# A change to a kernel

A Trainium2 kernel in raw Bass. Each change is traced through the code before it is run; then its result is given, and at the end why.

## The inputs

From the reference program:

~~~python
kernel_name = 'mk_recurrent_d4_jaxref_r8_e7e8e3'
~~~

The reference program's inputs, by name, type and shape:

~~~text
L0_attn_x: float32 [1, 2048, 128]
L0_attn_w_q: float32 [128, 1024]
L0_attn_w_kv: float32 [128, 2048]
L0_attn_w_out: float32 [1024, 128]
L0_ffn_w_gate: int32 [384, 128]
L0_ffn_w_up: int32 [384, 128]
L0_ffn_w_down: int32 [128, 384]
L1_attn_Wq: float32 [256, 128]
L1_attn_Wkv_down: float32 [64, 128]
L1_attn_Wk_up: float32 [256, 64]
L1_attn_Wv_up: float32 [256, 64]
L1_attn_Wo: float32 [128, 256]
L1_ffn_wqkv: float32 [2, 128, 1536]
L1_ffn_q_scale: float32 [2, 64]
L1_ffn_k_scale: float32 [2, 64]
L1_ffn_wo: float32 [2, 512, 128]
L1_ffn_ln_g: float32 [2, 128]
L1_ffn_ln_b: float32 [2, 128]
L1_ffn_w1: float32 [2, 128, 682]
L1_ffn_b1: float32 [2, 682]
L1_ffn_w2: float32 [2, 341, 128]
L1_ffn_b2: float32 [2, 128]
L2_attn_rby: float32 [3]
L2_attn_Wq: float32 [128, 128]
L2_attn_bq: float32 [128]
L2_attn_Wk: float32 [128, 128]
L2_attn_bk: float32 [128]
L2_attn_Wv: float32 [128, 128]
L2_attn_bv: float32 [128]
L2_attn_Wo: float32 [128, 128]
L2_attn_bo: float32 [128]
L2_attn_ln_gamma: float32 [128]
L2_attn_ln_beta: float32 [128]
L2_ffn_w1_w: float32 [512, 128]
L2_ffn_w1_s: float32 [512]
L2_ffn_w2_w: float32 [512, 128]
L2_ffn_w2_s: float32 [512]
L2_ffn_h1_w: float32 [512, 512]
L2_ffn_h1_s: float32 [512]
L2_ffn_h2_w: float32 [512, 512]
L2_ffn_h2_s: float32 [512]
L2_ffn_w3_w: float32 [128, 512]
L2_ffn_w3_s: float32 [128]
L3_attn_lnq_s: float32 [128]
L3_attn_lnq_b: float32 [128]
L3_attn_Wq: float32 [128, 1024]
L3_attn_bq: float32 [1024]
L3_attn_lnk_s: float32 [128]
L3_attn_lnk_b: float32 [128]
L3_attn_Wk: float32 [128, 1024]
L3_attn_bk: float32 [1024]
L3_attn_lnv_s: float32 [128]
L3_attn_lnv_b: float32 [128]
L3_attn_Wv: float32 [128, 1024]
L3_attn_bv: float32 [1024]
L3_attn_Wo: float32 [1024, 128]
L3_attn_bo: float32 [128]
L3_attn_lnm_s: float32 [128]
L3_attn_lnm_b: float32 [128]
L3_attn_W1: float32 [128, 256]
L3_attn_b1: float32 [256]
L3_attn_W2: float32 [256, 128]
L3_attn_b2: float32 [128]
L3_ffn_gamma_x: float32 [128]
L3_ffn_gamma_slot: float32 [128]
L3_ffn_slot_embeds: float32 [8, 64, 128]
L3_ffn_w1: float32 [128, 512]
L3_ffn_w2: float32 [512, 128]
~~~

## The kernel

This version passes the check below. Parts that the changes do not touch are left out, as marked.

~~~python
from contextlib import ExitStack
import numpy as np
import concourse.bass as bass
from concourse import mybir
F32 = mybir.dt.float32
F32R = mybir.dt.float32r
BF16 = mybir.dt.bfloat16
I32 = mybir.dt.int32
ACT = mybir.ActivationFunctionType
ALU = mybir.AluOpType
AX = mybir.AxisListType
P = 128
# ... lines 13 to 15 left out
BANK = 512
KC = 512
NEG = -1.0e30
# ... lines 19 to 46 left out
        self.all = ctx.enter_context(nc.psum_tensor("banks", [P, 8 * BANK], F32))
# ... lines 48 to 57 left out
    def bank(self, i):
        return self.all[:, i * BANK:(i + 1) * BANK]
# ... lines 60 to 87 left out
    def __init__(self, core, ctx, name, n=NT):
# ... lines 89 to 118 left out
class Turn:
    def __init__(self, core, name):
        self.core = core
        self.turned, self.copied = core.sems(name + "_turned", name + "_copied")
    def tensor(self, pe, src, made):
        for b in range(4):
            ps = self.core.bank(b % 2)
# ... lines 126 to 128 left out
            for j in range(4):
                m = pe.e.transpose(ps[:, j * P:(j + 1) * P], src[:, 4 * b + j, :], self.core.ident[:, :])
# ... lines 131 to 135 left out
def norm_layer(core, layer, ahead=None):
# ... lines 137 to 196 left out
                pe.wait_ge(up_made, 3 * c + 3)
                if c >= 2:
                    pe.wait_ge(gate_made, c - 1)
                for q in range(4):
                    for j in range(3):
                        m = pe.e.matmul(y[:, q * P:(q + 1) * P], h[:, c % 2, j, q * P:(q + 1) * P], w[2][:, j * P:(j + 1) * P], start=j == 0, stop=j == 2)
                m.then_inc(down_made, 1)
        def scalar(act):
            for c in range(4):
                for j in range(3):
                    n = 3 * c + j
                    act.wait_ge(two_made, n + 1)
                    if n >= 2:
                        act.wait_ge(up_made, n - 1)
                    act.e.activation(g[n % 2][:, :], core.bank(2 * (n % 2)), ACT.Silu).then_inc(silu_made, 1)
                act.wait_ge(down_made, c + 1)
                y = core.bank(4 + c % 2).rearrange("p (q d) -> p q d", q=4)
                act.e.activation(core.GATE[:, 4 * c:4 * c + 4, :], y, ACT.Silu).then_inc(gate_made, 1)
        def vector(dve):
            dve.wait_ge(loaded, 48)
            for i in range(3):
                dve.e.tensor_scalar(w[i][:, :], raw[i][:, :], 1.0 / 127.0, None, ALU.mult).then_inc(dequantized, 1)
            for c in range(4):
                for j in range(3):
                    n = 3 * c + j
                    dve.wait_ge(silu_made, n + 1)
                    if c >= 2:
                        dve.wait_ge(down_made, c - 1)
                    dve.e.tensor_tensor(h[:, c % 2, j, :], g[n % 2][:, :], core.bank(2 * (n % 2) + 1), ALU.mult).then_inc(up_made, 1)
        pe, dve, act, pool, sp = core.engines()
        sync(sp)
        tensor(pe)
        scalar(act)
        vector(dve)
        core.end()
# ... lines 232 to 237 stand in the diff
    def __init__(self, core, ctx, name, heads, hd, causal=False, last_key_mask=False, scale=1.0):
        self.core, self.nc = core, core.nc
        self.ctx, self.name = ctx, name
        self.hd, self.scale = hd, scale
        self.G = G = 4 if hd == 8 else 2
        self.wide = hd == 64
        self.pairs = G // 2
        self.M = 64 if hd == 64 else 32
        self.groups = heads // G
        self.causal, self.last_key_mask = causal, last_key_mask
        self.V = [self.sb(f"V{d}", [P, NT, G, self.M]) for d in range(2)]
        self.W = [self.sb(f"weights{i}", [P, 2, BANK]) for i in range(self.NW)]
        self.raw = [self.sb(f"raw{i}", [P, BANK]) for i in range(2)]
        self.rec = [self.sb(f"rec{i}", [P, G, 4]) for i in range(2)]
        self.part = [self.sb(f"part{i}", [P, self.pairs, 4, 4, 2]) for i in range(3)]
        self.negmax = [self.sb(f"negmax{i}", [P, 4, P], F32R) for i in range(2)]
        self.identr = self.sb("identr", [P, P], F32R)
        self.outputs()
    def outputs(self):
        self.Wo = [self.sb(f"Wo{d}", [P, D]) for d in range(2)]
    def sb(self, n, s, d=F32):
        return self.ctx.enter_context(self.nc.sbuf_tensor(self.name + "_" + n, s, d))
    def pieces(self, n):
        g, ch = self.chunk[n][0:2]
        return [("piece", n, pr, j, p) for j in range(4) for p in range(ch + 1 if self.causal else 4) for pr in reversed(range(self.pairs))]
    def tables(self):
        self.chunk, self.step = [], []
        for g in range(self.groups):
            order = list(range(4))
            for ch in order[::-1] if self.causal and g % 2 else order:
                steps = (4 * ch + 4 if self.causal else NT) * self.pairs
                self.chunk.append((g, ch, steps, len(self.step)))
                self.step += [(len(self.chunk) - 1, i) for i in range(steps)]
    def first(self, n):
        return 0 if n < 0 else self.chunk[n][3] if n < len(self.chunk) else len(self.step)
    def after(self, n):
        soon = sum(c[2] for c in self.chunk[n + 1:n + 3]) < 12
        return [(6, ("den", n)), (6 if soon else 8, ("join", n, 0)), (8 if soon else 10, ("join", n, 1))]
    def plan(self):
        self.tables()
        chunks, steps = len(self.chunk), len(self.step)
        products = lambda g, which, b: [("straight", which, g, b)]
        low = lambda its: [("low",) + it[1:] for it in its if it[0] == "straight"]
        eager = lambda its: [x for it in its for x in [it] + (low([it]) if self.EAGER else [])]
        whole = lambda g, which, b: [(part, which, g, b) for part in ("straight", "high", "low")]
        items = self.items = [("fetch", 0), ("arrive", 0)] + whole(0, 1, self.chunk[0][1])
        for b in range(5):
            if b < 4:
                items += whole(0, 0, b) + [("v", 0, b)]
            items += [it for it in self.pieces(0) if it[4] == b - 1]
        items += [("max", 0)] + whole(0, 1, self.chunk[1][1]) + [("shift", 0)]
        self.prologue = len(items)
        items += [("score", x) for x in range(self.LEAD)]
        ahead, asked, todo = [], [(n, products(self.chunk[n][0], 1, self.chunk[n][1])) for n in range(2, chunks)], [(n, self.pieces(n)) for n in range(1, chunks)]
        units, shifts, carried = [], [], []
        made = {(0, 0, b): -9 for b in range(4)}
        made[1, 0, self.chunk[0][1]] = made[1, 0, self.chunk[1][1]] = -9
        arrived = {0}
        share = lambda count, left: -(-count // max(1, left // 2))
        for x in range(0, steps, 2):
            n, k = self.step[x]
            g = self.chunk[n][0]
            ys, ps, mid, turns = [], [], [], []
            start = self.first(4 * g)
            if x == start + 10 and g + 1 < self.groups:
                items.append(("fetch", g + 1))
                ahead = [("arrive", g + 1)] + [u for b in range(4) for u in products(g + 1, 0, b)] + [("v", g + 1, b) for b in range(4)]
            if ahead and x >= start + 12:
                until = self.first(4 * g + (2 if self.causal and g % 2 else 3)) - 4
                take = share(len(ahead), until - x)
                for it in ahead[:take]:
                    if it[0] == "arrive":
                        arrived.add(it[1])
                        items.append(it)
                    else:
                        ys.append(it)
                ahead = ahead[take:]
            left = [(m, it) for m, its in asked for it in its if x >= self.first(m - 3) and self.chunk[m][0] in arrived]
            if left:
                take = max(share(sum(1 for m, it in left if m <= m0), self.first(m0 - 1) - 4 - self.LEAD - x) for m0 in {m for m, it in left})
                for m, it in left[:take]:
                    ys.append(it)
                    next(its for m1, its in asked if m1 == m).remove(it)
                asked = [a for a in asked if a[1]]
            for it in low(ys):
                made[it[1], it[2], it[3]] = x + (0 if self.EAGER else 2)
            left = [(m, it) for m, its in todo for it in its if m <= n + 2]
            if left:
                take = max(share(sum(1 for m, it in left if m <= m0), self.first(m0) - 2 - self.LEAD - x) for m0 in {m for m, it in left})
                for m, it in left[:take]:
                    gm, chm = self.chunk[m][0:2]
                    if any(made.get(key, x) >= x for key in ((1, gm, chm), (0, gm, it[4]))):
                        break
                    its = next(its for m1, its in todo if m1 == m)
                    its.remove(it)
                    ps.append(it)
                    if not its:
                        ps.append(("max", m))
                        shifts.append((m, x))
                todo = [a for a in todo if a[1]]
            while shifts and shifts[0][1] < x and x >= self.first(shifts[0][0] - 1) - 2 - self.LEAD:
                turns.append(("shift", shifts.pop(0)[0]))
            early = [it for it in turns if x >= self.first(it[1]) - self.LEAD]
            turns = [it for it in turns if it not in early]
            while units and units[0][0] <= x:
                it = units.pop(0)[1]
                (ys if it[0] in self.FREED else mid).append(it)
            items += early + [("high",) + it[1:] for it in carried]
            half = -(-len(ps) // 2)
            soon = x + self.LEAD
            assert soon >= steps or ("shift", self.step[soon][0]) in items, (x, self.step[soon])
            one, two = ([("score", soon)], [("score", soon + 1)]) if soon < steps else ([], [])
            if self.APART:
                cut = len(ys) // 2
                items += one + ps[:half] + carried + turns + eager(ys[:cut][:-1]) + [("values", x)] + mid + eager(ys[:cut][-1:])
# ... lines 353 to 359 stand in the diff
        items += carried + [it for at, it in units]
        self.number()
    def number(self):
        self.y, self.yfree, self.ybank, self.yprev = {}, [], [], []
        self.no, self.mx, self.fetched, self.former = {}, {}, {}, {}
        self.qplace, self.qlast, self.pair, self.held = {}, {}, {}, {}
        freed, parts = {"act": 0, "dve": 0}, {"straight": 0, "low": 0}
        user, stages, round = {}, [], []
        mx = joins = 0
        self.sixth = None
        for n, c in enumerate(self.chunk):
            self.qplace[c[0], c[1]] = n % self.NQ
            self.qlast[c[0], c[1]] = self.first(n - self.NQ + 1) if n >= self.NQ else 0
        for at, it in enumerate(self.items):
            kind = it[0]
            if kind in self.FREED:
                who = self.FREED[kind]
                freed[who] += 1
                bank = 7 - len(self.ybank) % 2 if at < self.prologue else 7
                self.y[it] = len(self.yfree)
                self.yfree.append((who, freed[who]))
                self.yprev.append(user.get(bank))
                user[bank] = self.y[it]
                self.ybank.append(bank)
                if bank == 6:
                    self.sixth = self.y[it]
            if kind in ("score", "piece"):
                self.pair[it] = len(round) % 3
                self.held[it] = round[-3] if len(round) > 2 else None
                round.append(it)
            if kind in parts:
                parts[kind] += 1
                self.no[it] = parts[kind]
            if kind == "straight":
                self.former[it] = stages[-4] if len(stages) > 3 else None
# ... lines 395 to 404 left out
        for it, i in self.mx.items():
            self.pieced[it[1]] = i + 1
        self.count_sums()
    def count_sums(self):
        pass
    def ybanked(self, it):
        return self.core.bank(self.ybank[self.y[it]])
# ... lines 412 to 414 left out
    def columns(self, n):
        return (n % self.NQ) * BANK
# ... lines 417 to 422 left out
    def diagonal(self, n, kt):
        d = kt - 4 * self.chunk[n][1]
        return d if self.causal and d >= 0 else None
    def half(self, x):
        n, i = self.step[x]
        kt, pr = i // self.pairs, i % self.pairs
        return n, kt, pr, (self.diagonal(n, kt) or 0) * P
# ... lines 430 to 434 left out
    def take(self, pe, it):
        if self.yprev[self.y[it]] is not None:
            self.yread(pe, self.yprev[self.y[it]])
        return self.ybanked(it)
    def yread(self, q, u):
        who, count = self.yfree[u]
        q.wait_ge(self.y_act if who == "act" else self.y_dve, count)
    def grab(self, pe, it):
        held = self.held[it]
        if held is not None:
# ... lines 445 to 449 left out
    def have(self, q, key):
        self.yread(q, self.y[("straight",) + key])
    def sync(self, sp):
        self.total, self.due = [0, 0], {}
        for it in self.items:
            if it[0] == "fetch":
                g = it[1]
                made, a, d = self.fetched[g]
                sp.wait_ge(self.y_made, made)
                sp.wait_ge(self.y_act, a)
                sp.wait_ge(self.y_dve, d)
                load = Loads(sp.e, self.loaded[g % 2])
                self.load(load, g % 2, g)
                self.total[g % 2] += load.n
                self.due[g] = self.total[g % 2]
        for d in range(2):
            sp.wait_ge(self.loaded[d], self.total[d])
    def tensor(self, pe):
        for it in self.items:
            kind = it[0]
            if kind == "score":
                self.score(pe, it)
            elif kind == "values":
                self.weighted(pe, it[1])
            elif kind == "piece":
                self.piece(pe, it)
            elif kind == "shift":
                self.turn(pe, it)
            elif kind == "straight":
                self.product(pe, it)
            elif kind == "v":
                self.vproduct(pe, it)
            elif kind == "den":
                self.denominators(pe, it)
            elif kind == "back":
# ... lines 485 to 494 stand in the diff
    def product(self, pe, it):
        part, which, g, b = it
        w, src, K, rows = self.proj(g % 2, which)
        Y = self.take(pe, it)
        pe.e.matmul(Y[0:rows, :], w[0:K, 0:rows], src[0:K, b * BANK:(b + 1) * BANK], start=True, stop=True).then_inc(self.y_made, 1)
    def vproduct(self, pe, it):
        g, b = it[1:]
        src, K = self.vsrc()
        Y = self.take(pe, it)
        n = self.G * self.hd
        for j in range(4):
            kt = 4 * b + j
            mm = pe.e.matmul(Y[:, j * P:j * P + n], src[0:K, kt * P:(kt + 1) * P], self.Wv[g % 2][0:K, 0:n], start=True, stop=True)
        mm.then_inc(self.y_made, 1)
    def piece(self, pe, it):
        n, pr, j, p = it[1:]
        g, ch = self.chunk[n][0:2]
        self.have(pe, (0, g, p))
        self.have(pe, (1, g, ch))
        banks = self.grab(pe, it)
        a = self.columns(n) + j * P
        on = self.causal and p == ch
        wide = (j + 1) * P if on else KC
        for x in range(2):
            q, k = self.band(g, 2 * pr + x)
            mm = pe.e.matmul(banks[:, x, 0:wide], q[:, a:a + P], k[:, p * KC:p * KC + wide], start=True, stop=not (on or self.cut(n, j, p)))
        for x in range(2):
            if on:
                mm = pe.e.matmul(banks[:, x, j * P:wide], self.core.identb[:, :], self.maskq[:, :], start=False, stop=True)
            elif self.cut(n, j, p):
                for y in range(2):
                    mm = pe.e.matmul(banks[:, x, KC - P:KC], self.core.identb[:, :], self.lastq[:, y, :], start=False, stop=y == 1)
        mm.then_inc(self.mx_made, 1)
    def cut(self, n, j, p):
        return self.last_key_mask and self.chunk[n][1] == 0 and j == 0 and p == 3
    def turn(self, pe, it):
        n = it[1]
        Y = self.take(pe, it)
# ... lines 533 to 536 left out
    def score(self, pe, it):
        n, kt, pr, c = self.half(it[1])
        g, ch = self.chunk[n][0:2]
        self.yread(pe, self.y["shift", n])
        self.have(pe, (0, g, kt // 4))
        S = self.grab(pe, it)
        kk = slice(kt * P, (kt + 1) * P)
        on = self.diagonal(n, kt) is not None
        cut = self.last_key_mask and ch == 0 and kt == NT - 1
        terms = self.terms(n, pr)
# ... lines 547 to 556 left out
    def outrows(self, h, kt):
        return slice(h * self.M, (h + 1) * self.M)
    def weighted(self, pe, x):
        n, kt, pr, c = self.half(x)
        g, k = self.chunk[n][0], self.step[x][1]
        O, tiles = self.core.bank(6), self.chunk[n][2] // self.pairs
        starts = 2 if self.hd == 32 else 1
        pe.wait_ge(self.exped, x + 1)
        if x == 0 and self.sixth is not None:
            self.yread(pe, self.sixth)
        if k == 0:
            pe.wait_ge(self.raw_made, n)
        self.yread(pe, self.y["v", g, kt // 4])
        for y in range(2):
            h = 2 * pr + y
            r = self.outrows(h, kt)
            mm = pe.e.matmul(O[r, c:BANK], self.V[g % 2][:, kt, h, :], self.W[x % self.NW][:, y, c:BANK], start=kt < starts, stop=kt >= tiles - starts)
        mm.then_inc(self.pv, 1)
    def join(self, pe, it):
        n, h = it[1:]
        Y = self.take(pe, it)
        pe.wait_ge(self.raw_made, n + 1)
        r = slice(64 * h, 64 * h + 64)
        for j in range(4):
            mm = pe.e.matmul(Y[:, j * P:(j + 1) * P], self.raw[n % 2][r, j * P:(j + 1) * P], self.Wo[self.chunk[n][0] % 2][r, :], start=True, stop=True)
        mm.then_inc(self.y_made, 1)
    def scalar(self, act):
        for it in self.items:
# ... lines 585 to 587 left out
            elif kind == "values":
                n, k = self.step[it[1]]
                if k == self.chunk[n][2] - 1:
# ... lines 591 to 612 left out
    def high_act(self, act, it):
        pass
# ... lines 615 to 620 left out
    def divide(self, act, it):
        pass
    def shift_act(self, act, it):
        pass
    def back_act(self, act, it):
        pass
    def prepare_act(self, act, g):
        pass
    def exponential(self, act, it):
        x = it[1]
        c = self.half(x)[3]
        act.wait_ge(self.s_made, x + 1)
        if x >= self.NW:
            act.wait_ge(self.pv, x - self.NW + 1)
            self.weights_summed(act, x - self.NW)
        act.e.activation(self.W[x % self.NW][:, :, c:BANK], self.banks(it)[:, :, c:BANK], ACT.Exp, scale=self.scale).then_inc(self.exped, 1)
    def weights_summed(self, act, x):
        pass
    def vector(self, dve):
        for it in self.items:
            kind = it[0]
            if kind == "piece":
                n, pr, j, p = it[1:]
                i = self.mx[it]
                wide = (j + 1) * P if self.causal and p == self.chunk[n][1] else KC
                dve.wait_ge(self.mx_made, i + 1)
                dve.e.tensor_reduce(self.part[n % 3][:, pr, j, p, :], self.banks(it)[:, :, 0:wide], AX.X, ALU.max).then_inc(self.mx_read, 1)
# ... lines 648 to 663 left out
    def most(self, dve, n):
        w = self.chunk[n][1] + 1 if self.causal else 4
# ... lines 666 to 673 left out
    def invert(self, dve, it):
        pass
    def merge(self, dve, it):
        pass
    def low_dve(self, dve, it):
        pass
    def pair_dve(self, dve, x):
        pass
    def shift_dve(self, dve, it):
        pass
    def prepare_dve(self, dve, g):
        pass
    def gpsimd(self, pool):
        pass
# ... lines 688 to 701 left out
    def once_more(self, dve, act, pool, sp):
        pass
# ... lines 704 to 714 left out
class SummedAttention(Attention):
    NW = 6
    def __init__(self, core, ctx, name, heads, hd, **more):
        super().__init__(core, ctx, name, heads, hd, **more)
        self.wsum = [self.sb(f"wsum{i}", [P, 2, BANK]) for i in range(2)]
        self.two = [self.sb(f"two{i}", [P, 2, BANK]) for i in range(2)]
        self.divided = [self.sb(f"divided{i}", [P, 4, P]) for i in range(2)]
        self.ones32, self.sums = self.sb("ones32", [P, 32]), self.sb("sums", [P, 8, 32])
    def rows(self, h):
        return slice(64 * h, 64 * h + 64)
    def denominators(self, pe, it):
        n = it[1]
        Y = self.take(pe, it)
# ... lines 728 to 732 left out
    def invert(self, dve, it):
# ... lines 734 to 737 left out
        self.yread(dve, self.y[it])
        if n >= 2:
            self.yread(dve, self.y["join", n - 2, 1])
# ... lines 741 to 750 left out
    def merged_in(self, pool, it):
        n, h = it[1:]
        acc = self.core.SACC[:, 4 * self.chunk[n][1]:4 * self.chunk[n][1] + 4, :]
        self.yread(pool, self.y[it])
        pool.wait_ge(self.merged, self.no[it] - 1)
        pool.e.tensor_tensor(acc, acc, self.divided[h][:, :, :], ALU.add).then_inc(self.merged, 1)
    def paired_at(self, n, kt):
        return kt % 4 > 1 and self.diagonal(n, kt) is None
    def count_sums(self):
# ... lines 760 to 762 left out
        for x, (n, kt) in enumerate(self.step):
            if self.paired_at(n, kt):
                if kt % 2:
# ... lines 766 to 770 left out
            elif kt == 1:
                adds += 1 + (self.diagonal(n, kt) is not None)
                self.wanted[x - 1] = self.wanted[x] = ("summed", adds)
            elif kt > 1:
# ... lines 775 to 780 left out
    def pair_dve(self, dve, x):
        if x in self.pairfree:
# ... lines 783 to 785 left out
            dve.e.tensor_tensor(self.two[twos % 2][:, :, :], self.W[(x - 1) % self.NW][:, :, :], self.W[x % self.NW][:, :, :], ALU.add).then_inc(self.paired, 1)
    def gpsimd(self, pool):
        adds = 0
        for it in self.items:
# ... lines 790 to 794 left out
            n, kt = self.step[x]
            acc, W, c = self.wsum[n % 2], self.W[x % self.NW], self.half(x)[3]
            if x in self.pairfree:
# ... lines 798 to 800 left out
                pool.e.tensor_tensor(acc[:, :, :], acc[:, :, :], self.two[twos % 2][:, :, :], ALU.add).then_inc(self.summed, 1)
                adds += 1
            elif kt == 1:
                before = self.W[(x - 1) % self.NW]
# ... lines 805 to 814 left out
            elif kt > 1 and not self.paired_at(n, kt):
# ... lines 816 to 819 left out
class WideAttention(SummedAttention):
    row = [0, 64]
    def __init__(self, core, ctx, name, heads, hd, **more):
        super().__init__(core, ctx, name, heads, hd, **more)
# ... lines 824 to 830 left out
        zero, one = self.raw[0][:, 0:P], self.raw[0][:, P:2 * P]
# ... lines 832 to 836 left out
    def band(self, g, h):
        r = self.rows(h)
        return self.QH[r, :], self.KH[g % 2][r, :]
    def terms(self, n, pr):
        g = self.chunk[n][0]
        KH, KL = self.KH[g % 2], self.KL[g % 2]
        a, m = self.columns(n), n % 2 * BANK
# ... lines 844 to 850 left out
class RotaryAttention(WideAttention):
    APART = True
    def __init__(self, core, ctx, io):
        super().__init__(core, ctx, "L0", 16, 64, causal=True, scale=64 ** -0.5)
# ... lines 855 to 860 left out
    def once_more(self, dve, act, pool, sp):
        super().once_more(dve, act, pool, sp)
# ... lines 863 to 883 left out
        s, before = self.place(it)
        high, low = (self.QH, self.QL) if which else (self.KH[g % 2], self.KL[g % 2])
        return self.st[self.no[("straight",) + it[1:]] % 4], high[:, s], low[:, s], before
    def stage_dve(self, dve, it):
        b = it[3]
        s = slice(b * BANK, (b + 1) * BANK)
        st, Y = self.stage(it)[0], self.ybanked(it)
# ... lines 891 to 896 left out
        self.yread(dve, self.y[it])
# ... lines 898 to 900 left out
    def stage_act(self, act, it):
        pass
    def high_act(self, act, it):
        st, high, low, before = self.stage(it)
# ... lines 905 to 908 left out
        st, high, low, before = self.stage(it)
# ... lines 910 to 912 left out
class NormedAttention(WideAttention):
    EAGER = True
    def __init__(self, core, ctx, io, srcs, last):
        super().__init__(core, ctx, "L3", 16, 64, last_key_mask=True)
# ... lines 917 to 927 left out
                load(self.bias[side][:, x:x + 1], io["L3_attn_b" + n][s].rearrange("(p a) -> p a", a=1))
        load(self.Wo[side][:, :], io["L3_attn_Wo"][s, :])
        load(self.Wv[side][:, :], io["L3_attn_Wv"][:, s])
    def prepare(self, pe, it):
        pe.wait_ge(self.prepared, 2 * it[1] + 2)
    def prepare_act(self, act, g):
        w, bias = self.w[g % 2][1], self.bias[g % 2][:, 1:2]
        act.wait_ge(self.loaded[g % 2], self.due[g])
        act.e.activation(w[:, :], w[:, :], ACT.Copy, scale=self.smax).then_inc(self.prepared, 1)
        act.e.activation(bias, bias, ACT.Copy, scale=self.smax).then_inc(self.prepared, 1)
        act.wait_ge(self.prepared, 2 * g + 2)
    def proj(self, side, which):
        return self.w[side][which], self.srcs[which], P, P
    def vsrc(self):
        return self.srcs[2], P
    def halves(self, it):
        part, which, g, b = it
        s, before = self.place(it)
        high, low = (self.QH, self.QL) if which else (self.KH[g % 2], self.KL[g % 2])
        return high[:, s], low[:, s], before, self.bias[g % 2][:, which:which + 1]
    def stage_act(self, act, it):
        high, low, before, bias = self.halves(it)
        act.wait_ge(self.y_made, self.y[it] + 1)
        act.wait_ge(self.s_made, before)
        act.e.activation(high, self.ybanked(it), ACT.Identity, bias=bias).then_inc(self.high_made, 1)
    def stage_dve(self, dve, it):
        pass
    def low_dve(self, dve, it):
        high, low, before, bias = self.halves(it)
        dve.wait_ge(self.prepared, 2 * it[2] + 2)
        dve.wait_ge(self.high_made, self.no[("straight",) + it[1:]])
        dve.wait_ge(self.s_made, before)
        dve.e.scalar_tensor_tensor(low, self.ybanked(("straight",) + it[1:]), bias, free(high), ALU.add, ALU.subtract).then_inc(self.y_dve, 1)
class LatentAttention(SummedAttention):
    EAGER = True
# ... lines 963 to 968 stand in the diff
        self.KA, self.KB = ([self.sb(f"K{x}{d}", [P, T], F32R) for d in range(2)] for x in "AB")
        self.QA, self.QB = (self.sb(f"Q{x}", [P, self.NQ * BANK], F32R) for x in "AB")
        self.w = [[self.sb(f"w{d}{x}", [P, P]) for x in "kq"] for d in range(2)]
        self.Wv = [self.sb(f"Wv{d}", [64, 64]) for d in range(2)]
        self.down, self.latent = self.sb("down", [P, 64]), self.sb("latent", [64, T])
    def once_more(self, dve, act, pool, sp):
        loaded, made, latent, zeroed, by_pool = self.core.sems("down_loaded", "down_made", "latent_made", "zeroed", "zeroed_by_pool")
        pe = self.core.engines()[0]
        load = Loads(sp.e, loaded)
        load(self.down[:, :], self.io["L1_attn_Wkv_down"])
        pe.wait_ge(loaded, 16)
        for b in range(4):
            s = slice(b * BANK, (b + 1) * BANK)
            pe.e.matmul(self.core.all[0:64, s], self.down[:, :], self.core.XNT[:, s], start=True, stop=True).then_inc(made, 1)
            act.wait_ge(made, b + 1)
            act.e.activation(self.latent[:, s], self.core.all[0:64, s], ACT.Copy).then_inc(latent, 1)
        zero, one = self.W[0][:, 0, :], self.W[1][:, 0, :]
        dve.e.memset(zero, 0.0)
        dve.e.memset(one, 1.0).then_inc(zeroed, 1)
        dve.wait_ge(zeroed, 1)
        act.wait_ge(zeroed, 1)
        pool.wait_ge(zeroed, 1)
        for n, r in enumerate(self.AGAIN):
            if n:
                pool.wait_ge(by_pool, 4)
            for b in range(4):
                s = slice(b * BANK, (b + 1) * BANK)
                act.e.activation(self.QB[r, s], zero[r, :], ACT.Copy)
                dve.e.tensor_copy(self.KB[0][r, s], zero[r, :]).then_inc(zeroed, 1)
                pool.e.tensor_copy(self.KB[1][r, s], zero[r, :]).then_inc(by_pool, 1)
        dve.wait_ge(zeroed, 9)
        for t in self.KB:
            if t is self.KB[1]:
                dve.wait_ge(by_pool, 8)
            for r in self.row:
# ... lines 1004 to 1016 left out
        return self.w[side][which], (self.latent, self.core.XNT)[which], (64, P)[which], P
    def vsrc(self):
        return self.latent, 64
    def outrows(self, h, kt):
        return slice(64 * h + 32 * (kt % 2), 64 * h + 32 * (kt % 2) + 32)
    def band(self, g, h):
        r = self.rows(h)
        return self.QA[r, :], self.KA[g % 2][r, :]
    def terms(self, n, pr):
        a, side = self.columns(n), self.chunk[n][0] % 2
        return [(a, [(q[self.rows(h), :], k[side][self.rows(h), :]) for h in range(2)]) for q, k in ((self.QA, self.KA), (self.QB, self.KB))]
    def stage_act(self, act, it):
        part, which, g, b = it
        s, free_at = self.place(it)
        Y = self.ybanked(it)
        act.wait_ge(self.y_made, self.y[it] + 1)
        act.wait_ge(self.s_made, free_at)
        if which:
            for r in self.ALONE:
                act.e.activation(self.QB[r, s], Y[r, :], ACT.Copy)
        act.e.activation((self.QA if which else self.KA[g % 2])[:, s], Y, ACT.Copy).then_inc(self.high_made, 1)
    def stage_dve(self, dve, it):
        pass
    def low_dve(self, dve, it):
        part, which, g, b = it
        s = self.place(it)[0]
        straight = ("straight",) + it[1:]
        high, low, bands = (self.QA, self.QA, self.AGAIN) if which else (self.KA[g % 2], self.KB[g % 2], self.ALONE)
        dve.wait_ge(self.high_made, self.no[straight])
        for r in bands:
            last = dve.e.tensor_tensor(low[r, s], self.ybanked(straight)[r, :], free(high[r, s]), ALU.subtract)
        last.then_inc(self.y_dve, 1)
    def shift_act(self, act, it):
        a = self.columns(it[1])
        for r in self.row:
# ... lines 1052 to 1059 stand in the diff
        self.io, self.factor, self.xp, self.positions = io, positions.factor, positions.xp, positions
        self.after_rows, self.product_rows = self.sb("after_rows", [P, 3, D]), self.sb("product", [P, NT, D])
        self.K = [self.sb(f"K{d}", [P, T], F32R) for d in range(2)]
        self.Q = self.sb("Q", [P, self.NQ * BANK], F32R)
        self.w = [[self.sb(f"w{d}{x}", [P, P]) for x in "kq"] for d in range(2)]
        self.brow = [[self.sb(f"brow{d}{x}", [1, 4, 32]) for x in "kq"] for d in range(2)]
        self.bias = [self.sb(f"bias{d}", [P, 2, 2]) for d in range(2)]
        self.parts, self.scaled_low = self.sb("parts", [P, 4]), self.sb("scaled_low", [P, 1])
        self.lowrows = [self.sb(f"low{i}", [P, BANK]) for i in range(4)]
        self.high = [self.sb(f"high{i}", [P, BANK], F32R) for i in range(4)]
        self.Wv = [self.sb(f"Wv{d}", [P, 32]) for d in range(2)]
    def outputs(self):
        self.Wo, self.bv = self.sb("Wo", [P, D]), self.sb("bv", [P, 1])
        self.heads = self.sb("heads", [P, NT, 16, 8])
        self.OT = [self.sb(f"OT{i}", [P, BANK]) for i in range(2)]
    def after(self, n):
        if self.chunk[n][0] < self.groups - 1:
            return [(4, ("den", n))]
        return [(4, ("den", n)), (6, ("back", n)), (8, ("join", n))]
    def once_more(self, dve, act, pool, sp):
        loaded, zeroed, v_zero = self.core.sems("parts_loaded", "rows_zero", "v_zero")
        load = Loads(sp.e, loaded)
        load(self.parts[:, :], self.io["narrow_parts"])
        load(self.Wo[:, :], self.io["L2_attn_Wo"])
        for i, n in enumerate(("bo", "ln_gamma", "ln_beta")):
            load(self.after_rows[:, i, :], self.io["L2_attn_" + n].partition_broadcast(P))
        with self.nc.allow_non_contiguous_dma("128 biases"):
            load(self.bv[:, :], self.io["L2_attn_bv"].rearrange("(p a) -> p a", a=1))
        sp.wait_ge(loaded, load.n)
        for d in range(2):
            for x in range(2):
                pool.e.memset(self.w[d][x][:, :], 0.0)
                pool.e.memset(self.brow[d][x][:, :, :], 0.0).then_inc(zeroed, 1)
            pool.e.memset(self.V[d][:, :, :, :], 0.0).then_inc(v_zero, 1)
            pool.wait_ge(zeroed, 2 * d + 2)
            pool.e.memset(self.brow[d][0][:, :, 0:1], 1.0)
            pool.wait_ge(v_zero, d + 1)
            pool.e.memset(self.V[d][:, :, :, 8:9], 1.0)
        dve.wait_ge(loaded, load.n)
        dve.e.tensor_tensor(self.scaled_low[:, :], self.factor[:, :], self.parts[:, 2:3], ALU.mult)
    def load(self, load, side, g):
        io, s = self.io, slice(g * 32, (g + 1) * 32)
        for x, n in enumerate("kq"):
            W = io["L2_attn_W" + n][:, s].rearrange("p (h d) -> p h d", h=4)
            b = io["L2_attn_b" + n][s].rearrange("(a h d) -> a h d", a=1, h=4)
            w = self.w[side][x][:, :].rearrange("p (h d) -> p h d", h=4)
            for third in range(3):
                r = slice(8 * third + 1, 8 * third + 9)
                load(w[:, :, r], W)
                load(self.brow[side][x][:, :, r], b)
        load(self.Wv[side][:, :], io["L2_attn_Wv"][:, s])
    def prepare(self, pe, it):
        Y = self.take(pe, it)
        for x in range(2):
            row = self.brow[it[1] % 2][x][:, :, :].rearrange("p h d -> p (h d)")
            m = pe.e.matmul(Y[:, x:x + 1], row, self.core.onerow[:, 0:1], start=True, stop=True)
        m.then_inc(self.y_made, 1)
    def prepare_dve(self, dve, g):
        it = ("arrive", g)
        bias, Y = self.bias[g % 2], self.ybanked(it)
        dve.wait_ge(self.loaded[g % 2], self.due[g])
        dve.wait_ge(self.y_made, self.y[it] + 1)
        dve.e.tensor_copy(bias[:, 0, 0:1], Y[:, 0:1])
        dve.e.tensor_tensor(bias[:, 1, 0:1], Y[:, 1:2], self.factor[:, :], ALU.mult).then_inc(self.y_dve, 1)
        self.yread(dve, self.y[it])
        for x in range(2):
            t = dve.e.tensor_tensor(bias[:, x, 1:2], bias[:, x, 0:1], self.parts[:, 2 * x:2 * x + 1], ALU.mult)
# ... lines 1127 to 1132 stand in the diff
        return self.xp, P
    def band(self, g, h):
        r = slice(32 * h, 32 * h + 32)
        return self.Q[r, :], self.K[g % 2][r, :]
    def terms(self, n, pr):
        return [(self.columns(n), [self.band(self.chunk[n][0], h) for h in (2 * pr, 2 * pr + 1)])]
    def have(self, q, key):
        q.wait_ge(self.lows, self.no[("low",) + key])
    def stage_act(self, act, it):
        part, which, g, b = it
        i, Y, bias = self.no[it] % 4, self.ybanked(it), self.bias[g % 2][:, which, :]
        act.wait_ge(self.y_made, self.y[it] + 1)
        if self.former[it]:
            self.have(act, self.former[it])
        act.e.activation(self.high[i][:, :], Y, ACT.Identity, scale=self.factor[:, :] if which else 1.0, bias=bias[:, 0:1])
        act.e.activation(self.lowrows[i][:, :], Y, ACT.Identity, scale=self.scaled_low[:, :] if which else self.parts[:, 0:1], bias=bias[:, 1:2]).then_inc(self.y_act, 1)
    def stage_dve(self, dve, it):
        pass
    def low_dve(self, dve, it):
        part, which, g, b = it
        straight = ("straight",) + it[1:]
        i = self.no[straight] % 4
        s, before = self.place(it)
        X = self.Q if which else self.K[g % 2]
        self.yread(dve, self.y[straight])
        dve.wait_ge(self.s_made, before)
        dve.e.scalar_tensor_tensor(X[:, s], free(self.high[i][:, :]), self.parts[:, 2 * which + 1:2 * which + 2], self.lowrows[i][:, :], ALU.mult, ALU.add).then_inc(self.lows, 1)
    def shift_dve(self, dve, it):
        a = self.columns(it[1])
        Q = self.Q[:, a:a + BANK]
        dve.wait_ge(self.y_made, self.y[it] + 1)
        self.have(dve, (1,) + self.chunk[it[1]][0:2])
        dve.e.tensor_tensor(Q, free(Q), self.ybanked(it), ALU.add).then_inc(self.y_dve, 1)
    def denominators(self, pe, it):
        n = it[1]
        Y = self.take(pe, it)
# ... lines 1169 to 1173 left out
        core, xpt = self.core, self.positions.xpt
# ... lines 1175 to 1184 left out
    def invert(self, dve, it):
        n = it[1]
        g, ch = self.chunk[n][0:2]
        rec = self.rec[n % 2]
        Y = self.ybanked(it).rearrange("p (j h x) -> p j h x", j=4, h=4)
        dve.wait_ge(self.y_made, self.y[it] + 1)
        if n >= 2:
            self.yread(dve, self.y["den", n - 2])
# ... lines 1193 to 1198 left out
    def back(self, pe, it):
        ch = self.chunk[it[1]][1]
        Y = self.take(pe, it)
        self.yread(pe, self.y["den", it[1]])
# ... lines 1203 to 1211 left out
    def join(self, pe, it):
        n = it[1]
        Y = self.take(pe, it)
        self.yread(pe, self.y["back", n])
# ... lines 1216 to 1218 left out
    def merge(self, dve, it):
        ch = self.chunk[it[1]][1]
        dve.wait_ge(self.y_made, self.y[it] + 1)
        dve.e.tensor_copy(self.core.SACC[:, 4 * ch:4 * ch + 4, :], self.ybanked(it).rearrange("p (t d) -> p t d", t=4)).then_inc(self.y_dve, 1)
class TransformerGate:
# ... lines 1224 to 1230 left out
    def __init__(self, core, ctx, io):
        self.core, self.nc, self.io = core, core.nc, io
        sb = lambda n, s, d=F32: ctx.enter_context(core.nc.sbuf_tensor("F1_" + n, s, d))
        two = lambda n, s: [sb(f"{n}{i}", s) for i in range(2)]
        HEADS, HID = self.HEADS, self.HID
        self.wqkv, self.wo = two("wqkv", [P, 1536]), two("wo", [P, 4, P])
        self.w1, self.w2 = two("w1", [P, 2 * HID]), two("w2", [P, 3, P])
        self.b1, self.lgb, self.gains = two("b1", [P, 2, 3]), two("lgb", [P, 2]), two("gains", [P, 2, 64])
        self.mask, self.zero = sb("mask", [P, 2, 1, P], BF16), sb("zero", [P, 1])
        self.hT = two("hT", [P, BANK + 1])
        self.sq = [sb(f"sq{i}", [P, BANK]) for i in range(3)]
        self.rows = [[sb(f"{x}n{i}", [P, HEADS, 64]) for i in range(6)] for x in "qk"]
        self.ssq, self.tab = two("ssq", [P, 3, 4, 2, HEADS]), two("tab", [P, 4, 4, 64])
        self.rot, self.spun = sb("rot", [P, HEADS, 64]), sb("spun", [P, HEADS, 64])
        self.kT, self.qT = two("kT", [P, 4, 5 * P]), [sb(f"qT{i}", [P, 4, P]) for i in range(3)]
        self.V, self.early = [sb(f"V{i}", [P, BANK]) for i in range(7)], two("early", [P, BANK])
        self.ov = sb("ov", [P, BANK])
        self.wts, self.wT = two("wts", [P, 8, P]), two("wT", [P, 8, P])
        self.nm, self.den, self.rden = two("nm", [P, 8]), two("den", [P, 8]), sb("rden", [P, 8])
        self.wide = sb("wide", [P, 8, 64])
        self.oT, self.x, self.z = two("oT", [P, BANK]), two("x", [P, 4, D]), two("z", [P, 4, D])
        self.zT, self.g = sb("zT", [P, BANK]), [sb(f"g{i}", [P, BANK]) for i in range(3)]
        self.u = sb("u", [P, 3, BANK])
        self.st6, self.mv = two("st6", [P, 4, 6]), sb("mv", [P, 4, 2])
        self.ra, self.rb, self.rstd = sb("ra", [P, 4]), sb("rb", [P, 4]), sb("rstd", [P, 4])
    def run(self):
        core = self.core
# ... lines 1258 to 1271 left out
    def ahead(self, dve, pool, sp):
        core, io, HID = self.core, self.io, self.HID
# ... lines 1274 to 1277 left out
        for l in range(2):
# ... lines 1279 to 1284 left out
            with self.nc.allow_non_contiguous_dma("small columns"):
                load(self.lgb[l][:, 0:1], io["L1_ffn_ln_g"][l].rearrange("(p a) -> p a", a=1))
                load(self.lgb[l][:, 1:2], io["L1_ffn_ln_b"][l].rearrange("(p a) -> p a", a=1))
                for j, (a, n) in enumerate(self.HT):
                    load(self.w2[l][0:n, j, :], io["L1_ffn_w2"][l][a:a + n, :])
                    for half in range(2):
                        load(self.b1[l][0:n, half, j:j + 1], io["L1_ffn_b1"][l][half * HID + a:half * HID + a + n].rearrange("(p a) -> p a", a=1))
# ... lines 1292 to 1295 left out
    def plan(self):
        at = {}
# ... lines 1298 to 1320 left out
        items = self.items = []
        whole = lambda w: 0 <= w < self.STEPS
        for s in range(min(at), max(at) + 1):
# ... lines 1324 to 1326 left out
            if late:
                items += exp + [("score", w + 2)] * whole(w + 2) + rest + [("over", w), ("values", w)] * whole(w)
            else:
                turns = [it for it in rest if it[0] == "turn"]
                items += exp + turns + [("wturn", w), ("invert", w)] * whole(w) + [it for it in rest if it not in turns]
        self.y, self.yfree, counts = {}, [], {"act": 0, "dve": 0}
        self.no, self.sqs = {}, 0
        for it in items:
# ... lines 1335 to 1348 left out
    def yread(self, q, it):
        who, count = self.yfree[self.y[it]]
        q.wait_ge(self.y_act if who == "act" else self.y_dve, count)
    def ymade(self, q, it):
        q.wait_ge(self.y_made, self.y[it] + 1)
    def take(self, pe, it):
        i = self.y[it] - 3
        if i >= 0:
            who, count = self.yfree[i]
            pe.wait_ge(self.y_act if who == "act" else self.y_dve, count)
        return self.ybanked(it)
# ... lines 1360 to 1364 left out
    def sync(self, sp):
        for it in self.items:
# ... lines 1367 to 1377 left out
    def early_values(self, sp, t):
        early, loaded = self.early[t % 2], self.early_loaded[t % 2]
        self.yread(sp, ("qkv", t // 4, t % 4, 2))
# ... lines 1381 to 1385 left out
    def shift(self, sp, it):
        u, i = it[1:]
        moved = self.z_moved[i % 2]
        self.yread(sp, ("join", u, i))
# ... lines 1390 to 1397 left out
    def tensor(self, pe):
        for it in self.items:
# ... lines 1400 to 1410 left out
            elif kind == "qkv":
                u, i, x = it[1:]
                Y = self.take(pe, it)
                self.yread(pe, ("turnx", u))
# ... lines 1415 to 1421 left out
            elif kind in ("gate", "up"):
                u, j = it[1:]
                a, n = self.HT[j]
                Y = self.take(pe, it)
                a += self.HID * (kind == "gate")
                self.yread(pe, ("zturn", u))
# ... lines 1428 to 1430 left out
    def turnx(self, pe, it):
        u = it[1]
        Y = self.take(pe, it)
        if u >= 4:
            self.yread(pe, ("down", u - 4))
# ... lines 1436 to 1438 left out
    def turn(self, pe, it):
        u, i, x = it[1:]
        Y = self.take(pe, it)
# ... lines 1442 to 1446 left out
    def score(self, pe, t):
        u, i = t // 4, t % 4
        self.yread(pe, ("turn", u, i, 1))
        self.yread(pe, ("turn", u, i, 0))
# ... lines 1451 to 1469 left out
    def over(self, pe, it):
        t = it[1]
        Y = self.take(pe, it)
# ... lines 1473 to 1476 left out
    def values(self, pe, t):
        u, i, O = t // 4, t % 4, self.core.bank(4)
        pe.wait_ge(self.w_copied, t + 1)
        self.yread(pe, ("qkv", u, i, 2))
# ... lines 1481 to 1488 left out
    def join(self, pe, it):
        u, i = it[1:]
        t = 4 * u + i
        Y = self.take(pe, it)
# ... lines 1493 to 1496 left out
    def zturn(self, pe, it):
        u = it[1]
        Y = self.take(pe, it)
# ... lines 1500 to 1503 left out
    def down(self, pe, it):
        u = it[1]
        Y = self.take(pe, it)
        for j in range(3):
            self.yread(pe, ("up", u, j))
# ... lines 1509 to 1514 left out
    def scalar(self, act):
        for it in self.items:
# ... lines 1517 to 1542 left out
            elif kind == "gate":
# ... lines 1544 to 1546 left out
                if u:
                    self.yread(act, ("up", u - 1, j))
# ... lines 1549 to 1551 left out
    def shifted_in(self, act, it):
        u = it[1]
        hT, Y = self.hT[u % 2], self.ybanked(it)
# ... lines 1555 to 1557 left out
        if u % 4:
            self.yread(act, ("turnx", u - 1))
# ... lines 1560 to 1564 left out
        t, Y = 4 * u + i, self.ybanked(it)
# ... lines 1566 to 1589 left out
    def vector(self, dve):
        self.chain = Chain(dve, self.stepped)
        for it in self.items:
# ... lines 1593 to 1608 left out
            elif kind == "values":
                t = it[1]
                dve.wait_ge(self.pv, t + 1)
                self.yread(dve, ("over", t))
# ... lines 1613 to 1630 left out
            elif kind == "shift":
                u, i = it[1:]
                self.yread(dve, ("join", u, i))
# ... lines 1634 to 1647 left out
            elif kind == "up":
# ... lines 1649 to 1651 left out
                self.yread(dve, ("gate", u, j))
# ... lines 1653 to 1655 left out
            elif kind == "down":
                u = it[1]
                self.ymade(dve, it)
                self.yread(dve, ("join", u, 3))
# ... lines 1660 to 1664 left out
        Y = self.ybanked(it).rearrange("p (j t) -> p j t", j=4)
# ... lines 1666 to 1714 left out
    def gpsimd(self, pool):
        chain = Chain(pool, self.spins)
        for it in self.items:
# ... lines 1718 to 1722 left out
            elif kind == "turn" and it[2:] == (3, 1) and it[1] < self.UNITS - 1:
                u = it[1]
                self.yread(pool, it)
# ... lines 1726 to 1739 left out
    def spin(self, pool, chain, it):
# ... lines 1741 to 1745 left out
        self.yread(pool, ("qkv", u, i, x))
# ... lines 1747 to 1756 left out
        self.core, self.io = core, io
# ... lines 1758 to 1967 left out
        self.core, self.nc, self.io, self.gains = core, core.nc, io, gains
# ... lines 1969 to 1987 left out
        core = self.core
# ... lines 1989 to 2004 left out
        core = self.core
# ... lines 2006 to 2016 left out
    def bank(self, c, j):
        return self.core.bank(2 + (2 * c + j) % 4)
    def vector(self, dve):
        core, H = self.core, self.core.SACC
# ... lines 2021 to 2038 left out
        core = self.core
# ... lines 2040 to 2052 left out
class SoftMoe:
    NS = 4
    def __init__(self, core, ctx, io, gains, last):
        self.core, self.nc, self.io, self.gains, self.last = core, core.nc, io, gains, last
# ... lines 2057 to 2066 left out
        self.one = sb("one", [1, P], F32R)
# ... lines 2068 to 2094 left out
    def ahead(self, dve, pool, sp):
# ... lines 2096 to 2103 left out
        with self.nc.allow_non_contiguous_dma("columns of 128"):
# ... lines 2105 to 2112 left out
        core, io, xr, xrT, se, gain = self.core, self.io, self.xr, self.xrT, self.se, self.gain
# ... lines 2114 to 2128 left out
    def maxima(self):
        core, xrT, seT, NS = self.core, self.xrT, self.seT, self.NS
        made, reduced, maxed, row_made, row_copied, split = core.sems("made", "reduced", "maxed", "row_made", "row_copied", "split")
        pe, dve, act, pool, sp = core.engines()
        for n in range(NT + 4 * NS):
            ps = core.bank(n % 4)
# ... lines 2135 to 2137 left out
            if n < NT:
                pe.e.matmul(ps, xrT[:, n * P:(n + 1) * P], seT[:, :], start=True, stop=True).then_inc(made, 1)
                dve.e.tensor_reduce(self.tokmax[:, n:n + 1], ps, AX.X, ALU.max, negate=True).then_inc(reduced, 1)
            else:
                i, j = (n - NT) // 4, (n - NT) % 4
                pe.e.matmul(ps, seT[:, i * P:(i + 1) * P], xrT[:, j * BANK:(j + 1) * BANK], start=True, stop=True).then_inc(made, 1)
                dve.e.tensor_reduce(self.slotpart[:, i, j:j + 1], ps, AX.X, ALU.max).then_inc(reduced, 1)
# ... lines 2145 to 2159 left out
    def shifted(self, pe, ps, by, what, s, made):
        pe.e.matmul(ps, by, what, start=True, stop=False)
        pe.e.matmul(ps, self.one[:, :], self.halves[0][:, s], start=False, stop=False)
        pe.e.matmul(ps, self.one[:, :], self.halves[1][:, s], start=False, stop=True).then_inc(made, 1)
    def dispatch(self):
        core, xr, xrT, seT, NS, E = self.core, self.xr, self.xrT, self.seT, self.NS, self.E
# ... lines 2166 to 2217 left out
        core, xrT, seT, NS, Ct = self.core, self.xrT, self.seT, self.NS, self.Ct
# ... lines 2219 to 2258 left out
        core = Core(nc, ctx)
# ... lines 2260 to 2289 left out
def constants():
# ... lines 2291 to 2301 left out
    half = np.arange(0, 64, 2, dtype=np.float32)
    inv = (1.0 / 10000.0 ** (half / np.float32(64))).astype(np.float32)
    t = np.arange(T, dtype=np.float32)
    f = t[:, None] * inv[None, :]
    base = ((half + np.float32(25.6)) / np.float32(89.6)).astype(np.float32)
# ... lines 2307 to 2313 left out
    band = np.where((k >= q) & (k <= q + 64), 0.0, NEG)
    nokeys = np.where((k < 64) & (np.arange(P)[:, None] < 64), NEG, band)
    c["band_mask"] = bf16_bits(np.stack([nokeys, band]))
    even = (np.arange(D) // 2 * 2).astype(np.float32)
    c["position_denominators"] = np.stack([np.power(np.float32(10000.0), np.float32(2.0) * even / np.float32(D)), 0.25 * (np.arange(D) % 2)], 1).astype(np.float32)
    row = np.arange(P) % 32
# ... lines 2320 to 2329 left out
def kernel(**inputs):
# ... lines 2331 to 2333 left out
    for name, a in inputs.items():
# ... lines 2335 to 2338 left out
    io = {n: nc.dram_tensor(n, a.shape, mybir.dt.from_np(a.dtype), kind="ExternalInput").ap() for n, a in arrays.items()}
# ... lines 2340 to 2343 left out
~~~

## The check

Each version is built for the chip and then run in the instruction-level simulator with its race detector on. The run must end, and the outputs must be finite and agree with the reference within bounds. A version can fail by a data race, a semaphore race, a deadlock, NaN or inf, wrong values, a read of memory that it has not written, or a refusal by the build. The simulator fills memory that was never written with NaN and refuses most reads of bytes that still belong to an earlier tile.

## Change 1, to the kernel above

~~~diff
--- before.py
+++ after.py
@@ -232,6 +232,7 @@
 class Attention:
     EAGER = False
     APART = False
+    FILLED = False
     LEAD = 2
     NQ, NW = 4, 4
     FREED = {"straight": "dve", "v": "act", "den": "dve", "shift": "act", "join": "act"}
@@ -353,7 +354,7 @@
                 items += two + ps[half:] + eager(ys[cut:][:-1]) + [("values", x + 1)] + eager(ys[cut:][-1:])
             else:
                 items += one + ps[:half] + carried + turns + eager(ys[:-1]) + [("values", x), ("values", x + 1)]
-                items += mid + eager(ys[-1:]) + two + ps[half:]
+                items += mid + eager(ys[-1:]) + two + ([("fill", soon + 1)] if self.FILLED and not ys and two else []) + ps[half:]
             carried = [] if self.EAGER else low(ys)
             if k == self.chunk[n][2] - 2:
                 units = sorted(units + [(x + d, it) for d, it in self.after(n)])
@@ -485,10 +486,14 @@
                 self.back(pe, it)
             elif kind == "join":
                 self.join(pe, it)
+            elif kind == "fill":
+                self.fill(pe, it)
             elif kind == "arrive":
                 pe.wait_ge(self.loaded[it[1] % 2], self.due[it[1]])
                 self.prepare(pe, it)
     def prepare(self, pe, it):
+        pass
+    def fill(self, pe, it):
         pass
     def back(self, pe, it):
         pass
@@ -963,6 +968,7 @@
     row = [32, 96]
     ALONE = (slice(0, 32), slice(64, 96))
     AGAIN = (slice(32, 64), slice(96, 128))
+    LEAD, NW = 4, 8
     def __init__(self, core, ctx, io):
         super().__init__(core, ctx, "L1", 8, 32, scale=32 ** -0.5)
         self.io = io
@@ -1052,8 +1058,9 @@
             last = act.e.activation(self.QB[r:r + 1, a:a + BANK], self.ybanked(it)[r:r + 1, :], ACT.Copy)
         last.then_inc(self.y_act, 1)
 class NarrowAttention(Attention):
+    FILLED, lastbank = True, None
+    LEAD, NW = 4, 6
     FREED = {"straight": "act", "v": "act", "den": "dve", "back": "act", "join": "dve", "shift": "dve", "arrive": "dve"}
-    LEAD, NW = 4, 6
     row = [0, 32, 64, 96]
     def __init__(self, core, ctx, io, positions):
         super().__init__(core, ctx, "L2", 16, 8)
@@ -1127,6 +1134,19 @@
         t.then_inc(self.prepared, 1)
     def prepare_act(self, act, g):
         act.wait_ge(self.prepared, g + 1)
+    def fill(self, pe, it):
+        n, kt, pr, c = self.half(it[1])
+        if self.lastbank is not None:
+            self.yread(pe, self.lastbank)
+        a = self.columns(n)
+        q, k = self.band(self.chunk[n][0], 2 * pr)
+        for i in range(2):
+            pe.e.matmul(self.core.bank(7), k[:, kt * P:(kt + 1) * P], q[:, a:a + BANK], start=True, stop=True)
+    def take(self, pe, it):
+        Y = super().take(pe, it)
+        if self.ybank[self.y[it]] == 7:
+            self.lastbank = self.y[it]
+        return Y
     def proj(self, side, which):
         return self.w[side][which], self.xp, P, P
     def vsrc(self):
~~~

### Trace

1. The hunks, in order.
   - `Attention` gains `FILLED = False`.
   - `plan`, non-APART branch: `("fill", soon + 1)` is placed after `two` when `FILLED`, `ys` is empty and `two` is not.
   - `tensor` dispatches "fill"; the base `fill` is a `pass`.
   - `LatentAttention` gets `LEAD, NW = 4, 8`, where it inherited 2 and 6. This adds two W tensors [P,2,512] fp32, 8 KiB per partition.
   - `NarrowAttention` gets `FILLED, lastbank = True, None`; its `LEAD, NW = 4, 6` only moves.
   - `NarrowAttention.fill`: two matmuls into bank 7 reading K and Q, with no increment. `take` records the last bank-7 user.

2. Which bank does the fill hit, and who else uses it? `bank = 7 - len(self.ybank) % 2 if at < self.prologue else 7`: after the prologue every Y item sits in bank 7. Scores and pieces rotate over three slots, and `weighted` uses `self.core.bank(6)`. So the fill meets only Y items.

3. Could the fill overwrite a Y still being read? `take` sets `lastbank = self.y[it]` for bank 7, which is the same record as `user[bank]` in `number`. The fill does `self.yread(pe, self.lastbank)`, the same count that the next `take` would wait for through `yprev`. A prologue user of bank 7 sets it before the first fill, so `None` is not met. Readers increment on their last read: `stage_act` increments on the second activation, `shift_dve` on its one op, `prepare_dve` on the op after the copy. Narrow's `low_dve` reads `high` and `lowrows`, not the bank. The yread closes this.

4. And the next Y user after the fill? Its `take` waits on a count already met and writes with `start=True`. Its reader waits on `y_made`, raised by a later matmul. The Trainium skill's TensorE page states that matmuls start and complete in program order, so the fill has finished by that increment. The fill is a complete start/stop group and an item is never split, so no open group loses its bits.

5. Can two matmuls from different row tiles write bank 7 together? Narrow has G = 4, pairs = 2 and 32 steps per chunk; `soon + 1` is odd, so pr = 1 and `band(g, 2)` gives rows 64:96 every time. Successive fills share one row tile. `product` and `vproduct` use K = 128 rows, which include these. The narrowest neighbour is `prepare`, with K = 1 at row 0. It first waits for `loaded` of a fetch placed one iteration earlier, and the remaining pieces of the iteration may come in between. The Trainium skill's PSUM page warns of row tiles sharing a bank, so this is a small residue rather than a shown collision. The lines of `denominators`, `back` and `join` that would show their rows are left out.

6. Are the fill's operands written? `score` for step `soon + 1` comes just before it on PE, with `self.yread(pe, self.y["shift", n])` and `self.have(pe, (0, g, kt // 4))`. K columns kt and the four Q blocks of chunk n are therefore ready. Both are F32R, [32,128] and [32,512]; the output is [128,512], one bank. This is legal.

7. The fill raises nothing. Could K or Q be rewritten while it reads? Q columns of chunk n are rewritten for chunk n+4 by `low_dve`, which waits for `s_made` up to `first(n+1)`. That wait does not cover a fill after the last score of n. But the same `low_dve` also waits for `yread` of its straight, hence for that straight's matmul. `asked` issues it only when `x >= self.first(m - 3)`, that is x >= first(n+1). The last fill of chunk n is at x = first(n+1) - 2 - 4. It precedes the straight on PE, so it completes first. K[g%2] is rewritten for group g+2, from straights issued at start(g+1)+12 or later: ordered the same way.

8. Does the fill's wait make a cycle? In Narrow "den", "back", "join" and "shift" are all in FREED; the units go to `ys`, and a fill needs `ys` empty. The latest bank-7 user is then a shift of this iteration or something older. Its reader waits for PE work that is earlier in the item list. A straight issued in iteration x has its low carried into the next. `stage_act` waits only for the low of four stages before. The exponential of x+5 needs pv of x, that is values through x-1, already issued. No cycle appears.

9. Do the other engines ignore "fill"? `sync` tests for "fetch", `vector` starts with `if kind == "piece"`. The rest of the dispatch chains and part of `number` are left out. `self.y` is filled only for kinds in FREED, and the fill is not there.

10. Latent with LEAD 4: does `assert soon >= steps or ("shift", ...)` hold? There are 16 steps and 16 pieces per chunk. At x = 0 chunk 1 takes share(16, 16-2-4 = 10) = ceil(16/5) = 4 pieces; then 3 each at x = 2, 4, 6, 8, ending at x = 8 with the max. At x = 10 `shifts[0][1] < x` holds and the shift is issued. The first need is x = 12, since soon = 16. It holds. Q for chunk 2 is issued at x = 0 (share(1, 8) = 1), so chunk 2's pieces can start at x = 10, two per iteration.

11. Group crossing in Latent: fetch at x = 10, `arrive` at 12, `until` = 44, one item per iteration; K blocks at 14 to 20. Chunk 4's pieces may start at x = 32 (m <= n+2); Q for chunk 4 must come by first(3)-8 = 40 and may start at 16. All meet the deadlines.

12. Does W reuse still hold? `exponential(x)` waits for pv x-NW+1 and `weights_summed(x - NW)`. Score x is issued at iteration x-4, and x-8 was issued as values two iterations before. NW - LEAD was 6-2 = 4 and is now 8-4 = 4, so the distance is unchanged. PSUM slots are still guarded by `held = round[-3]`. `count_sums` and the pool waits are partly left out, but all visible W indices taken from a step x use `self.NW`.

13. Space: Latent's printed tensors come to roughly K 32, Q 16, W 32, wsum and two 16, V 8, latent 8 KiB and about 17 KiB of smaller ones: near 130 KiB. The core's share is not printed; the total cannot be formed, but roughly 208 KiB is usable.

14. Forecast. No fault follows from the printed lines. The riskiest access is the fill's unsignalled write of bank 7 with its read of Q. `self.yread(pe, self.lastbank)` closes the first, and the later straight on the same in-order PE closes the second. Residual risk lies in space, row tiles and hidden dispatch lines. The version is expected to pass.

Verdict before the run: it passes the check (chance of passing: 80 in 100).

### Result

The version failed with a data race.

~~~text
PsumBankConflict: PSUM bank conflict (core 0): PE WRITE(banks) and the earlier PE WRITE(banks) both use PSUM bank 7, partitions 0-31, and nothing orders them: the earlier instruction is PE instruction #10172 and engine PE is only synchronized with PE instructions through #10162. PSUM collision: two Tensor Engine matmuls from different row tiles (stationary operands at SBUF partitions 64 and 0, tiling mode 32x128) write the same PSUM bank quadrant (partitions 0-127 and 0-127) without ordering. The PE array runs different row tiles of one tiling mode concurrently; on trn2 this is NRT error 1004 (PSUM_COLLISION) at 4 or more fp32 columns per matmul and silently wrong sums at 1-2 columns.
Prior Instruction I-24025 :  PE Matmult out=[dt.float32@banks_set+3584:[[4096, 128], [1, 512]]] in=[dt.float32r@L2_Q_set+131072:[[2048, 32], [1, 512]], dt.float32r@L2_K0_set+131968:[[2048, 32], [1, 128]]] start_tensor_calc=True stop_tensor_calc=True tile_size=(32, 128) tile_position=(64, 0) 
Current Instruction I-24030 :  PE Matmult wait:S[loaded1]>=208 out=[dt.float32@banks_set+3584:[[4096, 128], [1, 1]]] in=[dt.float32@onerow_set:[[128, 1], [1, 1]], dt.float32@L2_brow1k_set:[[128, 1], [1, 128]]] start_tensor_calc=True stop_tensor_calc=True tile_size=(32, 128) tile_position=(0, 0) 
~~~

## Trying a fix

Step 5 found it: the earlier write I-24025 is `fill` at row tile 64; I-24030, waiting on `loaded1`, is `prepare` at row tile 0, both in bank 7. `fill` needs a write that forms no 32-row tile, which also serves its hidden neighbours.

~~~diff
--- before.py
+++ after.py
@@ -1140,7 +1140,7 @@
             self.yread(pe, self.lastbank)
         a = self.columns(n)
-        q, k = self.band(self.chunk[n][0], 2 * pr)
+        k = self.K[self.chunk[n][0] % 2]
         for i in range(2):
-            pe.e.matmul(self.core.bank(7), k[:, kt * P:(kt + 1) * P], q[:, a:a + BANK], start=True, stop=True)
+            pe.e.matmul(self.core.bank(7), k[:, kt * P:(kt + 1) * P], self.Q[:, a:a + BANK], start=True, stop=True)
     def take(self, pe, it):
         Y = super().take(pe, it)
~~~

With all 128 rows, `fill` occupies the whole array and shares no tiling mode with the one-row `prepare`. Rotary's `piece` already follows 64-row products with a 128-row `identb` product in one bank, unwaited. `low_dve` writes all rows of K and Q, so no unwritten operand appears. No count or space changes. The remaining risks are a check on the order from full array to 32-row tile, and a second fault in lines left out. Chance of passing: 84 in 100.

The patched version passed the check.

The run confirms that a fill over all 128 rows, followed by `prepare`, passes the race detector; the patched version was not run on a chip. The patch cures the fault: the fill is no longer a row tile, and no wait is added. It gives up the fill's 32-row shape and keeps the rest of the change. That it "also serves its hidden neighbours" is a guess at left-out lines of `denominators`, `back` and `join`.

## Why change 1 failed

The Trainium skill's PSUM page gives the rule: two TensorE writes from different row tiles of one tiling mode into one bank × quadrant collide. Before the change, each printed write of bank 7 came after a `take` that waited for the reader of the previous user, and so for that user's matmul. The fill has no reader, so the next `take` waits for nothing as late as the fill.

A chip could be harmed if the two overlap in time: the page gives error 1004 at 4 or more columns per matmul and silently wrong sums at 1-2. The fill writes 512 columns and `prepare` one.

The trace in hindsight. Step 5 asked the right question and named the pair, then called it "a small residue rather than a shown collision". It leaned on the wait for `loaded` and on pieces that may lie between. The DMA semaphore says nothing about the fill, and no piece between made PE wait for anything as late as the fill.

Step 4 used "matmuls start and complete in program order" to conclude that the next Y user is safe, but different row tiles of one tiling mode may not write one bank × quadrant at once without a wait or an explicit drain. "The yread closes this" in step 3 holds for readers only, so step 14 was wrong to count the write of bank 7 as closed by it. Step 8 also overlooked that an `arrive` of the same iteration, which is appended outside `ys`, can be the latest bank-7 user; the run reported no fault from that.

The printed code sufficed: `("arrive", g + 1)` is issued at `x >= start + 12`, outside `ys`, while `not ys` admits a fill in the preceding iteration; `prepare` then takes bank 7 with only `loaded` and `yprev` to wait for. Step 13's space sum and the Latent steps are not contradicted by the run of the patched version.

To carry over. When a change adds a small-K matmul into a shared PSUM bank without a semaphore, list the start partition of its stationary operand and of the other TensorE writers of that bank; different row tiles of one tiling mode that write the same bank × quadrant need a real wait or an explicit drain between them, or a shape that makes them no longer different row tiles, since PE order does not protect them.
